# A change to a kernel

A Trainium2 kernel in Tile for eight cores. Each change is traced through the code before it is run; then its result is given, and at the end why.

## The inputs

From the reference program:

~~~python
kernel_name = 'mk_rec_standalone_d1_rec_r8_c379e7'
_drawn_inputs = setup_float32
def setup_float32(seed: int=0):
    np.random.seed(seed)
    _w = jnp.asarray
    def _rec_inputs():
        import jax
        import jax.numpy as jnp
        _rk = jax.random.key(0)
        r_x = -0.000292821 + 1.00034 * jax.random.normal(jax.random.fold_in(_rk, 1), (512, 64, 32), jnp.float32)
        return r_x
    r_x = _rec_inputs()
    def _L0_rec_setup():
        import jax, jax.numpy as jnp
        import numpy as np
        B, F, E = (256, 64, 32)
        H1, H2 = (64, 64)
        def _cin_layer(x0, hidden, W, b, n_fields, h_prev):
            Wr = W.reshape(W.shape[0], n_fields, h_prev)
            z = jnp.einsum('ofh,bef,beh->boe', Wr, x0, hidden) + b[:, None]
            return jax.nn.relu(z)
        key = jax.random.key(0)
        k_x, k_w1, k_b1, k_w2, k_b2 = jax.random.split(key, 5)
        x = jax.random.normal(k_x, (B, F, E), dtype=jnp.float32)
        lim1 = float(np.sqrt(6.0 / (F * F + 2 * H1)))
        W1 = jax.random.uniform(k_w1, (2 * H1, F * F), jnp.float32, -lim1, lim1)
        b1 = jnp.zeros((2 * H1,), jnp.float32)
        lim2 = float(np.sqrt(6.0 / (F * H1 + H2)))
        W2 = jax.random.uniform(k_w2, (H2, F * H1), jnp.float32, -lim2, lim2)
        b2 = jnp.zeros((H2,), jnp.float32)
        return {'x': x, 'W1': W1, 'b1': b1, 'W2': W2, 'b2': b2}
    _L0_rec_all = _L0_rec_setup()
    _L0_rec_in = {k: v for k, v in _L0_rec_all.items() if k in ('W1', 'b1', 'W2', 'b2')}
    del _L0_rec_all
    return {'r_x': r_x, 'L0_rec_W1': _L0_rec_in['W1'], 'L0_rec_b1': _L0_rec_in['b1'], 'L0_rec_W2': _L0_rec_in['W2'], 'L0_rec_b2': _L0_rec_in['b2']}
def setup_float32(seed=0):
    import zlib
    import numpy as np
    out = dict(_drawn_inputs(seed))
    spreads = {'L0_rec_b1': (0.0, 0.1), 'L0_rec_b2': (0.0, 0.1)}
    factors = {}
    for name, (base, spread) in spreads.items():
        noise = np.random.default_rng([zlib.crc32(name.encode()), seed]).standard_normal(out[name].shape)
        drawn = base * np.exp(spread * noise) if base else spread * noise
        out[name] = jnp.asarray(drawn.astype(out[name].dtype))
    for name, factor in factors.items():
        out[name] = (out[name] * factor).astype(out[name].dtype)
    return out
def setup_inputs():
    return {k: jnp.asarray(v).astype(jnp.bfloat16) for k, v in setup_float32(0).items()}
~~~

## The kernel

This version passes the check below.

~~~python
import contextlib
import numpy as np
import ml_dtypes
import concourse.bass as bass
from concourse import mybir
ALU = mybir.AluOpType
AF = mybir.ActivationFunctionType
BF = mybir.dt.bfloat16
F32 = mybir.dt.float32
X_AX = mybir.AxisListType.X
SQ_UV = []
P_UV = [(0, 1), (0, 2), (0, 3), (1, 2), (1, 3), (2, 3)]
SIZES = (16, 16, 16, 16)
NC_ = len(SIZES)
OFF = [sum(SIZES[:c]) for c in range(NC_)]
NP_ = 2 * len(P_UV)
NS = 2 * len(SQ_UV) + 5
L1, L2, L3, LD = NS - 5, NS - 3, NS - 2, NS - 1
NT = NP_ + NS
JMIN = min(v for _, v in P_UV)
NJ = 4 - JMIN
SQ_NAMES = [f"sq{u}{v}{k}" for u, v in SQ_UV for k in range(2)] + ["L1a", "L1b", "L2", "L34", "D"]
ORDER = """
    x0zm x0a i2 xs2 idn S_L1 w1:s cent EF EH Ex3 a0_D:v S_small Ex7 Xb_2 Vx3:v Ex0 Vx7:a xs3 Ey3 pmisc Vx0:v Ex4
    ni Vy3:a s0_L34 Xa_2 Vx4:v s0_L1a a0_L34 Y_2 s0_L1b pr0_03:v a0_L1a Ey2 Ex5 a0_L1b s0_L2 g_L1:v g_L2:p Ey1
    g_L3:v Vy2:a Tq0 gp_23:p Vy1:v Wq0:a TL2 z1_0_L1a Vx5:v WL2:a z1_0_L1b gp_12:p a0_L2 z1_0_L34 gp_03:v Ex1 Y_3
    gp_02:v z1_0_L2 Vx1:a pr0_02:p Td gp_13:v Xb_3 gp_01:v Tp2 Wd pr0_13:v Ex2 Xa_3 Tp0 z1_0_D xs1 Wp2:v Wp0:a
    Ex6 Tp4 x0_2 pr0_12:v Vx6:a pr0_01:p z1_0_p030 z1_0_p020 w2 Wp4:a pr2_12:v z1_0_p031 z1_0_p121 Vx2:a x0_3
    z1_0_p131 pr2_23:v z1_0_p130 z1_0_p021 pr0_23:v z1_2_p231 pr2_01:p z1_0_p120 pr2_02:v z1_0_p010 z1_0_p230
    pr2_03:v z1_0_p011 z1_0_p231 z1_2_p021 pr2_13:v r1_0 z1_2_p121 z1_2_p031 z1_2_p230 Eh0_3 Eh0_0 pr3_03:v
    pr3_12:p Eh0_2 Xb_1 Vh0_0:a Eh0_1 pr3_02:v z1_2_p120 Vh0_3:a Xa_1 z1_2_p030 pr3_23:v Vh0_2:a z1_2_p011 Y_1
    s2_2 a3_D:v Vh0_1:a pr3_01:p s2_0 pr3_13:v x0_1 a2_D:a z1_3_p120 Q0_3:v zb_0 a2_L2 z1_2_p010 z1_2_p131 a2_L1b
    z1_2_p130 z1_2_L2 a2_L34 Q0_0:v z1_2_p020 Q0_7:p z1_2_L1b a2_L1a z1_2_L34 z1_2_D z1_2_L1a Q0_4:v z1_3_p131
    r1_2 s3_2 z1_3_p121 a3_L34 Q0_2:v hs_2 T2 z1_3_p020 W2:a z1_3_L34 a3_L2 z1_3_p231 pr1_12:v z1_3_p030 s1_2
    pr1_23:v s1_0 pr1_03:p z1_1_p120 a1_L1b a1_D:v hl_2 z1_1_p231 Q0_6:v z1_1_p121 a1_L2 z1_1_p230 a1_L1a
    z1_1_L1b z1_1_L2 a1_L34 pr1_13:v z1_1_D z1_1_L1a bc2 pr1_01:p z1_1_p031 pr1_02:v z1_1_p131 z1_1_p130 Q0_5:v
    z1_1_L34 z1_1_p021 z1_1_p020 z1_1_p030 Q2_6:v z1_3_p010 Q2_7:p z1_1_p010 z1_1_p011 z2_0_3 r1_1 Q0_1:v z2_0_0
    hs_1 z2_0_4 Q2_4:v z2_0_1 z2_0_7 Q2_2:v z1_3_L2 z1_3_p011 z1_3_p021 hl_1 Q2_5:p s3_0 Q2_0:v z1_3_p031 a3_L1a
    z1_3_p230 z1_3_D a3_L1b z1_3_L1a Q2_1:v z2_0_2 z1_3_L1b z1_3_p130 Q2_3:v z2_0_6 r1_3 z2_0_5 hs_3 Q1_4:v zb_2
    z2_2_6 r2_0:a Q1_2:p z2_2_0 Q1_3:v z2_2_7 z2_2_3 hl_3 z2_2_2 Q1_1:v z2_2_4 z2_2_1 Q1_6:v z2_2_5 s1 Q1_0:p
    Q1_7:v r2_2:a e_2 e_0 Q1_5:v zb_1 m_2:a s1c:a z2_1_3 m_0:a s1m z2_1_7 s1k:a Q3_6:v z2_1_5 z2_1_4 Q3_1:v
    z2_1_2 bz_2 bz_0 Q3_3:p z2_1_0 Q3_7:v z2_1_6 o_0 z2_1_1 o_2 Q3_4:v zb_3 z2_3_1 r2_1:a e_1 z2_3_6 m_1:a Q3_2:v
    z2_3_4 z2_3_7 Q3_0:v z2_3_2 bz_1 bz_4 z2_3_3 Q3_5:v o_1 z2_3_0 o_4 z2_3_5 r2_3:a e_3 m_3:a bz_3 o_3
""".split()
def input_shard_spec():
    return {"r_x": (("core_a", "core_b", "hbm"), None, None)}
def _pairs():
    sq = [[(8 * a + u + 4 * k, 4 * b + v) for a in range(8) for b in range(16)] for u, v in SQ_UV for k in range(2)]
    l1 = [(4 * k + u, 32 + 4 * kk + u) for u in range(4) for k in range(8) for kk in range(8)]
    l2 = [(32 * g + 4 * k + u, 32 * g + 16 + 4 * kk + u)
          for g in range(2) for u in range(4) for k in range(4) for kk in range(4)]
    l3 = [(16 * g + 4 * k + u, 16 * g + 8 + 4 * kk + u)
          for k in range(2) for u in range(4) for g in range(4) for kk in range(2)]
    l4 = [(8 * g + u, 8 * g + u + 4) for u in range(4) for g in range(8)]
    return sq + [l1[:128], l1[128:], l2, l3 + l4]
def _tables():
    c = np.zeros((128, LD, 64), np.float32)
    for t, prs in enumerate(_pairs()):
        for p, (f, h) in enumerate(prs):
            c[p, t, f] = -1
            c[p, t, h] = -1
    e = np.zeros((128, 4, 16), np.float32)
    for p in range(128):
        for g in range(4):
            e[p, g, 4 * g + p // 32] = 1
    return np.concatenate([c.reshape(128, LD * 64), e.reshape(128, 64)], 1).astype(ml_dtypes.bfloat16)
def _ap(t, off, dims):
    base = t[:, 0:1]
    return bass.AP(base.tensor, base.offset + off, [list(base.ap[0])] + [list(d) for d in dims])
def kernel(tc, ins, outs):
    nc = tc.nc
    x, W1, b1, W2, b2 = (ins[k] for k in ("r_x", "L0_rec_W1", "L0_rec_b1", "L0_rec_W2", "L0_rec_b2"))
    out = outs[0]
    ni_tab = nc.inline_tensor(_tables(), name="ni_tab")
    W = [32 * n for n in SIZES]
    xs = {c: nc.dram_tensor(f"xs{c}", (64, W[c]), BF) for c in range(1, NC_)}
    hs = {c: nc.dram_tensor(f"hs{c}", (64, W[c]), BF) for c in range(1, NC_)}
    DV, PL, AC, PE, SP = nc.vector, nc.gpsimd, nc.scalar, nc.tensor, nc.sync
    ENG = {"a": AC, "v": DV, "p": PL, "s": SP}
    with (
        tc.sbuf_pool(name="one", bufs=1) as one,
        tc.sbuf_pool(name="p3", bufs=3) as p3,
        tc.sbuf_pool(name="qp", bufs=11) as qp,
        tc.psum_pool(name="pa", bufs=5) as pa,
        tc.psum_pool(name="pz", bufs=3) as pz,
        tc.manual_schedule(),
    ):
        x0 = one.tile([128, 2048], BF, name="x0")
        x0z = one.tile([128, W[0]], BF, name="x0z")
        w1 = one.tile([128, 4096], BF, name="w1")
        w2 = one.tile([64, 512], BF, name="w2")
        zz = one.tile([128, 512], BF, name="zz")
        junk = one.tile([128, 1], BF, name="junk")
        w2m = one.tile([128, 256], BF, name="w2m")
        X = [one.tile([128, 8, W[c]], BF, name=f"X{c}") for c in range(NC_)]
        Y = [one.tile([128, NJ, W[c]], BF, name=f"Y{c}") for c in range(NC_)]
        ni = one.tile([128, LD + 1, 64], BF, name="ni")
        bb = one.tile([128, 1], BF, name="bb")
        bias = one.tile([128, 1], F32, name="bias")
        idn = one.tile([128, 128], BF, name="idn")
        i2 = one.tile([128, 64], BF, name="i2")
        EF = one.tile([128, 8, 128], BF, name="EF")
        EH = one.tile([128, 4, 128], BF, name="EH")
        S = one.tile([128, LD, 128], BF, name="S")
        wg = one.tile([128, NT - 1, 128], BF, name="wg")
        w1t = one.tile([128, NT, 128], BF, name="w1t")
        w2t = one.tile([128, 8, 256], BF, name="w2t")
        R1 = one.tile([128, 2048], BF, name="R1")
        b2r = one.tile([1, 64], BF, name="b2r")
        ones = one.tile([1, 128], BF, name="ones")
        ROWS = SIZES + (64,)
        mine = [one.tile([n, 64], BF, name=f"mine{k}") for k, n in enumerate(ROWS)]
        every = [one.tile([n, 8, 64], BF, name=f"every{k}") for k, n in enumerate(ROWS)]
        S1 = one.tile([128, 64], BF, name="S1")
        ps, sq, pr, z1s, z2s, H, Q, R2, cnt = {}, {}, {}, {}, {}, {}, {}, {}, {}
        def bank():
            return pa.tile([128, 512], F32, name="pst", tag="pa")
        def cols(c):
            return slice(32 * OFF[c], 32 * OFF[c] + W[c])
        def evac(eng, dst, src, scale=1.0):
            if eng is AC:
                if scale == 1.0:
                    AC.copy(dst, src)
                else:
                    AC.mul(dst, src, scale)
            elif scale == 1.0:
                DV.tensor_copy(out=dst, in_=src)
            else:
                DV.tensor_scalar(out=dst, in0=src, scalar1=scale, scalar2=None, op0=ALU.mult)
        def xdma(eng, dst, c):
            eng.dma_start(out=dst.rearrange("f (b e) -> f b e", e=32),
                          in_=x[OFF[c]:OFF[c] + SIZES[c]].rearrange("b f e -> f b e"))
        def sel(dst, a, adims, b=None, bdims=None, eng=DV):
            if b is None:
                eng.tensor_copy(out=dst, in_=_ap(i2, a, adims))
            else:
                eng.tensor_tensor(out=dst, in0=_ap(i2, a, adims), in1=_ap(i2, b, bdims), op=ALU.add)
        def consts(n):
            if n == "i2":
                PL.memset(i2[:], 0.0)
                for base in (0, -64):
                    PL.affine_select(out=i2[:], in_=i2[:], compare_op=ALU.not_equal, fill=1.0, base=base,
                                     pattern=[[-1, 64]], channel_multiplier=1)
            elif n == "idn":
                PL.memset(idn[:], 0.0)
                PL.affine_select(out=idn[:], in_=idn[:], compare_op=ALU.not_equal, fill=1.0, base=0,
                                 pattern=[[-1, 128]], channel_multiplier=1)
            elif n == "S_small":
                for g in range(2):
                    sel(S[:, L2, 64 * g:64 * g + 64].rearrange("f (u a b) -> f u a b", u=4, a=4),
                        32 * g, [[1, 4], [4, 4], [0, 4]], 32 * g + 16, [[1, 4], [0, 4], [4, 4]], PL)
                for k in range(2):
                    sel(S[:, L3, 32 * k:32 * k + 32].rearrange("f (u g b) -> f u g b", u=4, g=4),
                        4 * k, [[1, 4], [16, 4], [0, 2]], 8, [[1, 4], [16, 4], [4, 2]], PL)
                sel(S[:, L3, 64:96].rearrange("f (u g) -> f u g", u=4), 0, [[1, 4], [8, 8]], 4, [[1, 4], [8, 8]], PL)
                PL.memset(S[:, L3, 96:128], 0.0)
            elif n == "x0zm":
                DV.memset(x0z[64:128, :], 0.0)
            elif n == "pmisc":
                PL.dma_start(out=bb[:, 0:1], in_=b1[:].unsqueeze(1))
                PL.memset(wg[:, G + L3, 96:128], 0.0)
                PL.memset(w1t[64:128, G + LD, :], 0.0)
                PL.dma_start(out=b2r[:], in_=b2[:].unsqueeze(0))
                PL.memset(ones[:], 1.0)
            elif n == "EH":
                sel(EH[:].rearrange("f j (a b) -> f j a b", a=8), 0, [[1, 4], [0, 8], [4, 16]])
            elif n == "EF":
                sel(EF[:].rearrange("f i (a b) -> f i a b", a=8), 0, [[1, 8], [8, 8], [0, 16]])
            elif n == "S_L1":
                sel(S[:, L1:L1 + 2, :].rearrange("f t (u a b) -> f (t u) a b", u=2, a=8),
                    0, [[1, 4], [4, 8], [0, 8]], 32, [[1, 4], [0, 8], [4, 8]])
            else:
                u, v = int(n[2]), int(n[3])
                k = SQ_UV.index((u, v))
                sel(S[:, 2 * k:2 * k + 2, :].rearrange("f t (a b) -> f t a b", a=8),
                    u, [[4, 2], [8, 8], [0, 16]], v, [[0, 2], [0, 8], [4, 16]])
        G = NP_
        def gather(n, eng):
            def add(dst, a, adims, b, bdims):
                eng.tensor_tensor(out=dst, in0=_ap(w1, a, adims), in1=_ap(w1, b, bdims), op=ALU.add)
            if n == "g_L1":
                add(wg[:, G + L1:G + L1 + 2, :].rearrange("o t (u a b) -> o (t u) a b", u=2, a=8),
                    32, [[65, 4], [256, 8], [4, 8]], 2048, [[65, 4], [4, 8], [256, 8]])
            elif n == "g_L2":
                for g in range(2):
                    add(wg[:, G + L2, 64 * g:64 * g + 64].rearrange("o (u a b) -> o u a b", u=4, a=4),
                        2080 * g + 16, [[65, 4], [256, 4], [4, 4]], 2080 * g + 1024, [[65, 4], [4, 4], [256, 4]])
            elif n == "g_L3":
                for k in range(2):
                    add(wg[:, G + L3, 32 * k:32 * k + 32].rearrange("o (u g b) -> o u g b", u=4, g=4),
                        256 * k + 8, [[65, 4], [1040, 4], [4, 2]], 512 + 4 * k, [[65, 4], [1040, 4], [256, 2]])
                add(wg[:, G + L3, 64:96].rearrange("o (u g) -> o u g", u=4),
                    4, [[65, 4], [520, 8]], 256, [[65, 4], [520, 8]])
            else:
                u, v = int(n[-2]), int(n[-1])
                k = G + 2 * SQ_UV.index((u, v)) if n.startswith("g_") else 2 * P_UV.index((u, v))
                add(wg[:, k:k + 2, :].rearrange("o t (a b) -> o t a b", a=8),
                    64 * u + v, [[256, 2], [512, 8], [4, 16]], 64 * v + u, [[4, 2], [8, 8], [256, 16]])
        def tgroup(n):
            if n == "L2":
                return G + L2, 2
            k = int(n[1:])
            if n[0] == "q":
                return G + 2 * k, min(4, L1 + 2 - 2 * k)
            return 2 * k, min(4, NP_ - 2 * k)
        def transp(n):
            ps[n] = bank()
            t0, m = tgroup(n)
            for k in range(m):
                PE.matmul(ps[n][:, 128 * k:128 * k + 128], lhsT=wg[:, t0 + k, :], rhs=idn[:], start=True, stop=True)
        def transp_evac(n, eng):
            t0, m = tgroup(n)
            evac(eng, w1t[:, t0:t0 + m, :], ps[n][:, 0:128 * m].rearrange("p (t o) -> p t o", t=m),
                 0.5 if t0 >= G else 1.0)
        def diag():
            ps["d"] = bank()
            d = ps["d"][0:64, 0:128]
            PE.matmul(d, lhsT=_ap(w1, 0, [[65, 64]]), rhs=idn[:], start=True, stop=False)
            for t in range(LD):
                PE.matmul(d, lhsT=ni[:, t, :], rhs=w1t[:, G + t, :], start=False, stop=(t == L3))
        def zbank():
            return pz.tile([128, 512], F32, name="z", tag="z")
        def z1_tile(c, n):
            if c not in z1s:
                z1s[c] = zbank()
                cnt["z1", c] = 0
            if n[0] == "p":
                t = 2 * P_UV.index((int(n[1]), int(n[2]))) + int(n[3])
                rhs = pr[c][:, t, 0:W[c]]
            else:
                t = G + SQ_NAMES.index(n)
                rhs = sq[c][:, t - G, 0:W[c]]
            k = cnt["z1", c]
            PE.matmul(z1s[c][:, 0:W[c]], lhsT=w1t[:, t, :], rhs=rhs, start=(k == 0), stop=(k == NT - 1))
            cnt["z1", c] = k + 1
        def zbank():
            return pz.tile([128, 512], F32, name="z", tag="z")
        def z2_bias(c):
            z2s[c] = zbank()
            n = W[c] // 128
            PE.matmul(z2s[c][:, 0:64 * n], lhsT=ones[:], rhs=b2r[:].unsqueeze(1).broadcast_to([1, n, 64]),
                      start=True, stop=False)
            cnt["z2", c] = 0
        def z2_tile(c, i):
            cnt["z2", c] += 1
            for t in range(4):
                for g in range(W[c] // 128):
                    PE.matmul(z2s[c][:, 64 * g:64 * g + 64], lhsT=Q[c, i][:, t, 128 * g:128 * g + 128],
                              rhs=w2t[:, i, 64 * t:64 * t + 64], start=False,
                              stop=(cnt["z2", c] == 8 and t == 3 and g == W[c] // 128 - 1))
        def expand(n):
            ps[n] = bank()
            if n[0] == "h":
                c, t = int(n[1]), int(n[3])
                PE.matmul(ps[n][:, 0:W[c]], lhsT=EH[64:128, t, :], rhs=R1[64:128, cols(c)], start=True, stop=True)
            else:
                lhs = EH if n[0] == "y" else EF
                PE.matmul(ps[n][:, 0:W[0]], lhsT=lhs[:, int(n[1]), :], rhs=x0z[:], start=True, stop=True)
        def expand_evac(n, eng):
            if n[0] == "h":
                c, t = int(n[1]), int(n[3])
                if c not in H:
                    H[c] = p3.tile([128, 4, 512], BF, name="H")
                evac(eng, H[c][:, t, 0:W[c]], ps[n][:, 0:W[c]])
            elif n[0] == "y":
                evac(eng, Y[0][:, int(n[1]) - JMIN, :], ps[n][:, 0:W[0]])
            else:
                evac(eng, X[0][:, int(n[1]), :], ps[n][:, 0:W[0]])
        def s1red():
            ps["s1"] = bank()
            rv = R1[:].rearrange("o (b e) -> o b e", e=32)
            for e in range(32):
                PE.matmul(ps["s1"][:, 0:64], lhsT=idn[:], rhs=rv[:, :, e], start=(e == 0), stop=(e == 31))
        def step(word):
            n, _, e = word.partition(":")
            eng = ENG.get(e)
            if n in ("i2", "idn", "S_small", "pmisc", "EH", "EF", "x0zm") or n.startswith("S_"):
                consts(n)
            elif n == "x0a":
                xdma(SP, x0z[0:64, :], 0)
            elif n == "w1":
                eng.dma_start(out=w1[:], in_=W1[:, :])
            elif n == "ni":
                SP.dma_start(out=ni[:].rearrange("p t f -> p (t f)"), in_=ni_tab[:, :])
            elif n.startswith("xs"):
                xdma(SP, xs[int(n[2:])][:, :], int(n[2:]))
            elif n.startswith("x0_"):
                c = int(n[3:])
                SP.dma_start(out=x0[:, cols(c)], in_=xs[c][:, :].unsqueeze(0).broadcast_to([2, 64, W[c]]))
            elif n.startswith("Y_"):
                c = int(n[2:])
                SP.dma_start(out=Y[c][:].rearrange("p j n -> p (j n)"),
                             in_=xs[c].rearrange("(h j) n -> h (j n)", j=4)[:, W[c] * JMIN:]
                             .unsqueeze(0).broadcast_to([8, 16, W[c] * NJ]))
            elif n.startswith(("Xa_", "Xb_")):
                c, k = int(n[3:]), 4 * int(n[1] == "b")
                SP.dma_start(out=X[c][:, k:k + 4, :].rearrange("p i n -> p (i n)"),
                             in_=xs[c].rearrange("(f i) n -> f (i n)", i=8)[:, W[c] * k:W[c] * (k + 4)]
                             .unsqueeze(1).broadcast_to([8, 16, 4 * W[c]]))
            elif n == "w2":
                SP.dma_start(out=w2[:].rearrange("o (f h) -> o f h", f=8),
                             in_=W2.rearrange("o (f i h) -> o f i h", i=8, h=64)[:, :, bass.ds(SP.partition_id(), 1), :]
                             .rearrange("o f i h -> o f (i h)"))
            elif n.startswith(("Ex", "Ey", "Eh")):
                expand(n[1:])
            elif n.startswith(("Vx", "Vy", "Vh")):
                expand_evac(n[1:], eng)
            elif n.startswith("g"):
                gather(n, eng)
            elif n == "Td":
                diag()
            elif n == "Wd":
                AC.copy(w1t[0:64, G + LD, :], ps["d"][0:64, 0:128])
                AC.copy(bias[:], bb[:])
            elif n == "T2":
                ps[n] = bank()
                for k in range(4):
                    PE.matmul(ps[n][:, 64 * k:64 * k + 64], lhsT=_ap(w2, k, [[4, 128]]), rhs=i2[0:64, :],
                              start=True, stop=True)
            elif n == "W2":
                evac(eng, w2m[:], ps["T2"][:, 0:256])
            elif n == "bc2":
                cc.remote_dma_broadcast_einops(w2t[:], w2m[:], remote_sem=cc.sems[NC_ + 1], repeat="R p f -> S p R f")
                cc.wait_inc(cc.sems[NC_ + 1], 16, acquire=[w2t[:]])
            elif n.startswith("T"):
                transp(n[1:])
            elif n.startswith("W"):
                transp_evac(n[1:], eng)
            elif n.startswith("z1_"):
                z1_tile(int(n[3]), n[5:])
            elif n.startswith("z2_"):
                z2_tile(int(n[3]), int(n[5]))
            elif n.startswith("pr"):
                c, u, v = int(n[2]), int(n[4]), int(n[5])
                if c not in pr:
                    pr[c] = p3.tile([128, NP_, 512], BF, name="pr")
                k = 2 * P_UV.index((u, v))
                eng.tensor_tensor(out=pr[c][:, k:k + 2, 0:W[c]], in0=X[c][:, u:u + 5:4, :],
                                  in1=Y[c][:, v - JMIN:v - JMIN + 1, :].broadcast_to([128, 2, W[c]]), op=ALU.mult)
            elif n.startswith("Q"):
                c, i = int(n[1]), int(n[3])
                Q[c, i] = qp.tile([128, 4, 512], BF, name="Q")
                eng.tensor_tensor(out=Q[c, i][:, :, 0:W[c]],
                                  in0=X[c][:, i, :].unsqueeze(1).broadcast_to([128, 4, W[c]]),
                                  in1=H[c][:, :, 0:W[c]], op=ALU.mult)
            elif n.startswith("r1_"):
                c = int(n[3:])
                AC.activation(out=R1[:, cols(c)], in_=z1s[c][:, 0:W[c]], func=AF.Relu, bias=bias[:])
            elif n.startswith("hs_"):
                c = int(n[3:])
                SP.dma_start(out=hs[c][:, :], in_=R1[64:128, cols(c)])
            elif n.startswith("hl_"):
                c = int(n[3:])
                H[c] = p3.tile([128, 4, 512], BF, name="H")
                SP.dma_start(out=H[c][:, :, 0:W[c]],
                             in_=hs[c].rearrange("(h t) n -> h t n", t=4).unsqueeze(0).broadcast_to([8, 16, 4, W[c]]))
            elif n.startswith("r2_"):
                c = int(n[3:])
                R2[c] = p3.tile([128, 256], BF, name="R2")
                h = W[c] // 2
                if eng is AC:
                    AC.activation(out=R2[c][:, 0:h], in_=z2s[c][:, 0:h], func=AF.Relu)
                else:
                    DV.tensor_scalar(out=R2[c][:, 0:h], in0=z2s[c][:, 0:h], scalar1=0.0, scalar2=None, op0=ALU.max)
            elif n.startswith("zb_"):
                z2_bias(int(n[3:]))
            elif n.startswith("e_"):
                c = int(n[2:])
                ps[n] = bank()
                m = W[c] // 128
                for g in range(m):
                    PE.matmul(ps[n][0:SIZES[c], 0:64], lhsT=ni[:, LD, 16 * g:16 * g + SIZES[c]],
                              rhs=R2[c][:, 64 * g:64 * g + 64], start=(g == 0), stop=(g == m - 1))
            elif n.startswith("m_"):
                c = int(n[2:])
                evac(eng, mine[c][:], ps[f"e_{c}"][0:SIZES[c], 0:64])
            elif n.startswith("bz_"):
                k = int(n[3:])
                cc.remote_dma_broadcast_einops(every[k][:], mine[k][:], remote_sem=cc.sems[k], repeat="R p f -> S p R f")
                cc.wait_inc(cc.sems[k], 16, acquire=[every[k][:]])
            elif n.startswith("o_"):
                k = int(n[2:])
                if k == NC_:
                    SP.dma_start(out=ov[:, :, 0:64], in_=every[k][:])
                else:
                    SP.dma_start(out=ov[OFF[k]:OFF[k] + SIZES[k], :, 64:128], in_=every[k][:])
            elif n == "s1":
                s1red()
            elif n == "s1c":
                evac(eng, S1[:], ps["s1"][:, 0:64])
            elif n == "s1m":
                ps[n] = bank()
                PE.matmul(ps[n][0:64, 0:64], lhsT=S1[:], rhs=idn[:, 0:64], start=True, stop=True)
            elif n == "s1k":
                evac(eng, mine[NC_][:], ps["s1m"][0:64, 0:64])
            elif n.startswith("s0_"):
                t = SQ_NAMES.index(n[3:])
                ps["a", 0, n[3:]] = p = bank()
                PE.matmul(p[:, 0:W[0]], lhsT=S[:, t, :], rhs=x0z[:], start=True, stop=True)
            elif n[0] == "s" and n[1].isdigit():
                c, k = int(n[1]), int(n[3:])
                for t in range(k, min(k + 2, LD)):
                    hf = t % 2
                    ps["a", c, SQ_NAMES[t]] = p = bank()
                    PE.matmul(p[:, 0:W[c]], lhsT=S[64 * hf:64 * hf + 64, t, :],
                              rhs=x0[64 * hf:64 * hf + 64, cols(c)], start=True, stop=True)
            elif n[0] == "a" and n[1].isdigit():
                c, m = int(n[1]), n[3:]
                if c not in sq:
                    sq[c] = p3.tile([128, NS, 512], BF, name="sq")
                dst = sq[c][:, SQ_NAMES.index(m), 0:W[c]]
                if m == "D":
                    src = x0z[:] if c == 0 else x0[:, cols(c)]
                    if eng is AC:
                        AC.activation(out=dst, in_=src, func=AF.Square)
                    else:
                        eng.tensor_tensor(out=dst, in0=src, in1=src, op=ALU.mult)
                    return
                AC.activation(out=dst, in_=ps["a", c, m][:, 0:W[c]], func=AF.Square)
            else:
                raise ValueError(word)
        cc = None
        ov = out.rearrange("(r p) f -> p r f", r=8)
        DV.memset(zz[:], 0.0)
        AC.activation(out=junk[:], in_=zz[:, 0:1], func=AF.Square)
        warm = zbank()
        for _ in range(6):
            PE.matmul(warm[:], lhsT=zz[:, 0:128], rhs=zz[:], start=True, stop=True)
        step("i2")
        step("idn")
        with contextlib.ExitStack() as stack:
            for word in ORDER:
                if word == "cent":
                    cc = stack.enter_context(
                        tc.collective(replica_groups=[list(range(8))], shared_outs=[w2t[:]] + [e[:] for e in every],
                                      sems=NC_ + 2))
                elif word not in ("i2", "idn"):
                    step(word)
~~~

## The check

Each version is built for the chip and then run in the instruction-level simulator with its race detector on. The run must end, and the outputs must be finite and agree with the reference within bounds. A version can fail by a data race, a semaphore race, a deadlock, NaN or inf, wrong values, a read of memory that it has not written, or a refusal by the build. The simulator fills memory that was never written with NaN and refuses most reads of bytes that still belong to an earlier tile. Tile gives a tile its slot at its first write; tiles of one tag take their slots in the order in which the code first writes them, while other ready work may be reordered; a deadlock over slots is found when the kernel is built. The race detector takes semaphore waits and drains, with what follows from them, as order. Queue order serves between TensorE's matmuls and transposes, except in the row-tile case below; on another engine it does not order a compute instruction's write after an earlier compute instruction's read, whatever the distance. It also counts as data races, when nothing orders them, two engines on one PSUM bank and 32-partition quadrant, reads included; two matmuls from different row tiles of one tiling mode into one bank and quadrant; and two Pool instructions in which different Q7 cores both read or both write the same 16 partitions, the cores being counted from each operand's start partition. A wait on an engine's compute instruction covers its earlier compute instructions. Most reads of SBUF or PSUM bytes last written under another tensor's name are refused, padding included.

## Change 1, to the kernel above

~~~diff
--- before.py
+++ after.py
@@ -21,26 +21,27 @@
 NJ = 4 - JMIN
 SQ_NAMES = [f"sq{u}{v}{k}" for u, v in SQ_UV for k in range(2)] + ["L1a", "L1b", "L2", "L34", "D"]
 ORDER = """
-    x0zm x0a i2 xs2 idn S_L1 w1:s cent EF EH Ex3 a0_D:v S_small Ex7 Xb_2 Vx3:v Ex0 Vx7:a xs3 Ey3 pmisc Vx0:v Ex4
-    ni Vy3:a s0_L34 Xa_2 Vx4:v s0_L1a a0_L34 Y_2 s0_L1b pr0_03:v a0_L1a Ey2 Ex5 a0_L1b s0_L2 g_L1:v g_L2:p Ey1
-    g_L3:v Vy2:a Tq0 gp_23:p Vy1:v Wq0:a TL2 z1_0_L1a Vx5:v WL2:a z1_0_L1b gp_12:p a0_L2 z1_0_L34 gp_03:v Ex1 Y_3
-    gp_02:v z1_0_L2 Vx1:a pr0_02:p Td gp_13:v Xb_3 gp_01:v Tp2 Wd pr0_13:v Ex2 Xa_3 Tp0 z1_0_D xs1 Wp2:v Wp0:a
-    Ex6 Tp4 x0_2 pr0_12:v Vx6:a pr0_01:p z1_0_p030 z1_0_p020 w2 Wp4:a pr2_12:v z1_0_p031 z1_0_p121 Vx2:a x0_3
-    z1_0_p131 pr2_23:v z1_0_p130 z1_0_p021 pr0_23:v z1_2_p231 pr2_01:p z1_0_p120 pr2_02:v z1_0_p010 z1_0_p230
-    pr2_03:v z1_0_p011 z1_0_p231 z1_2_p021 pr2_13:v r1_0 z1_2_p121 z1_2_p031 z1_2_p230 Eh0_3 Eh0_0 pr3_03:v
-    pr3_12:p Eh0_2 Xb_1 Vh0_0:a Eh0_1 pr3_02:v z1_2_p120 Vh0_3:a Xa_1 z1_2_p030 pr3_23:v Vh0_2:a z1_2_p011 Y_1
-    s2_2 a3_D:v Vh0_1:a pr3_01:p s2_0 pr3_13:v x0_1 a2_D:a z1_3_p120 Q0_3:v zb_0 a2_L2 z1_2_p010 z1_2_p131 a2_L1b
-    z1_2_p130 z1_2_L2 a2_L34 Q0_0:v z1_2_p020 Q0_7:p z1_2_L1b a2_L1a z1_2_L34 z1_2_D z1_2_L1a Q0_4:v z1_3_p131
-    r1_2 s3_2 z1_3_p121 a3_L34 Q0_2:v hs_2 T2 z1_3_p020 W2:a z1_3_L34 a3_L2 z1_3_p231 pr1_12:v z1_3_p030 s1_2
-    pr1_23:v s1_0 pr1_03:p z1_1_p120 a1_L1b a1_D:v hl_2 z1_1_p231 Q0_6:v z1_1_p121 a1_L2 z1_1_p230 a1_L1a
-    z1_1_L1b z1_1_L2 a1_L34 pr1_13:v z1_1_D z1_1_L1a bc2 pr1_01:p z1_1_p031 pr1_02:v z1_1_p131 z1_1_p130 Q0_5:v
-    z1_1_L34 z1_1_p021 z1_1_p020 z1_1_p030 Q2_6:v z1_3_p010 Q2_7:p z1_1_p010 z1_1_p011 z2_0_3 r1_1 Q0_1:v z2_0_0
-    hs_1 z2_0_4 Q2_4:v z2_0_1 z2_0_7 Q2_2:v z1_3_L2 z1_3_p011 z1_3_p021 hl_1 Q2_5:p s3_0 Q2_0:v z1_3_p031 a3_L1a
-    z1_3_p230 z1_3_D a3_L1b z1_3_L1a Q2_1:v z2_0_2 z1_3_L1b z1_3_p130 Q2_3:v z2_0_6 r1_3 z2_0_5 hs_3 Q1_4:v zb_2
-    z2_2_6 r2_0:a Q1_2:p z2_2_0 Q1_3:v z2_2_7 z2_2_3 hl_3 z2_2_2 Q1_1:v z2_2_4 z2_2_1 Q1_6:v z2_2_5 s1 Q1_0:p
-    Q1_7:v r2_2:a e_2 e_0 Q1_5:v zb_1 m_2:a s1c:a z2_1_3 m_0:a s1m z2_1_7 s1k:a Q3_6:v z2_1_5 z2_1_4 Q3_1:v
-    z2_1_2 bz_2 bz_0 Q3_3:p z2_1_0 Q3_7:v z2_1_6 o_0 z2_1_1 o_2 Q3_4:v zb_3 z2_3_1 r2_1:a e_1 z2_3_6 m_1:a Q3_2:v
-    z2_3_4 z2_3_7 Q3_0:v z2_3_2 bz_1 bz_4 z2_3_3 Q3_5:v o_1 z2_3_0 o_4 z2_3_5 r2_3:a e_3 m_3:a bz_3 o_3
+    x0zm x0a w1:a i2 xs1 idn EF ni S_small EH xs2 S_L1 Ex1 a0_D:v Ex5 Vx1:v Ey2 Vx5:a Ex0 Vy2:a s0_L34 Vx0:v
+    s0_L1b a0_L34 pr0_12:v s0_L2 a0_L1b s0_L1a g_L1:v gp_12:p a0_L2 Ey1 g_L2:v Y_1 Tq0 a0_L1a g_L3:v Ex2 Ey3
+    Wq0:v gp_02:p Xb_1 Vy1:a TL2 Vx2:v z1_0_L1b WL2:a Xa_1 z1_0_L1a Vy3:a Ex4 gp_23:v gp_03:p z1_0_L34 gp_13:v
+    x0_2 Td Vx4:a gp_01:v z1_0_L2 Xb_2 cent pr0_03:v Wd Tp2 Tp0 xs3 Wp2:a Tp4 pr0_13:v Ex6 Wp0:a x0_1 z1_0_p120
+    pmisc pr0_01:v z1_0_p121 Vx6:a Y_2 z1_0_p031 pr0_02:v z1_0_p030 Wp4:a z1_0_p010 Xa_2 pr0_23:v z1_0_p011
+    z1_0_p130 z1_0_p131 z1_0_p020 z1_0_p230 z1_0_p231 z1_0_p021 pr1_23:v pr1_02:p z1_0_D Ex3 pr1_01:v r1_0
+    z1_1_p230 z1_1_p231 Vx3:a pr1_12:v Ex7 Eh0_0 Vx7:a pr1_03:v Eh0_3 pr1_13:p Eh0_1 Vh0_0:a Xa_3 a2_D:v Eh0_2
+    Vh0_3:a z1_1_p021 a1_D:v w2 z1_1_p120 Vh0_1:v Vh0_2:a z1_1_p030 Xb_3 z1_1_p121 Q0_4:v z1_1_p010 z1_1_p020
+    Q0_1:p Y_3 s1_2 x0_3 s1_0 Q0_3:v a1_L34 z1_1_D z1_1_p011 a1_L1a z1_1_L34 a1_L1b z1_1_p130 pr2_01:v zb_0
+    z1_1_p131 a1_L2 z1_1_L1b Q0_5:v z1_1_L1a z1_1_p031 T2 z1_1_L2 pr2_02:v W2:a s2_0 r1_1 pr2_23:p z1_2_p010
+    Q0_7:v a2_L1b z1_2_p011 hs_1 z1_2_D a2_L1a s2_2 Q0_6:v z1_2_L1b a2_L34 z1_2_p021 z1_2_L1a bc2 a2_L2 pr3_01:p
+    z1_2_p230 Q0_0:v a3_D:a z1_2_L34 s3_2 hl_1 s3_0 a3_L2 z1_2_p020 pr3_13:v z1_2_L2 a3_L1a z1_2_p231 pr2_12:p
+    pr2_03:v a3_L1b z2_0_0 pr3_03:v a3_L34 z1_2_p030 z1_2_p031 Q0_2:v z2_0_4 z1_3_L34 pr3_02:p z2_0_6 pr2_13:v
+    z1_2_p120 z1_2_p121 pr3_12:v z1_2_p131 z1_2_p130 Q1_0:v z2_0_1 r1_2 Q1_1:p z2_0_3 hs_2 Q1_3:v z2_0_5 z1_3_L2
+    z1_3_p131 pr3_23:v z1_3_p021 z1_3_p010 z2_0_7 Q1_2:v z1_3_p011 hl_2 z1_3_p130 z1_3_p121 Q1_7:v z1_3_p231
+    z1_3_p020 z1_3_L1a Q1_6:p z1_3_p031 Q1_5:v z1_3_L1b z1_3_p230 z1_3_p120 z2_0_2 Q1_4:v z1_3_p030 r2_0:a z1_3_D
+    e_0 r1_3 zb_2 Q2_1:v zb_1 z2_1_3 m_0:a hs_3 z2_1_0 Q2_3:v z2_1_2 bz_0 Q2_5:p z2_1_1 Q2_4:v z2_1_5 z2_1_6 hl_3
+    z2_1_7 Q2_0:v o_0 z2_1_4 z2_2_1 Q2_6:v r2_1:a z2_2_3 e_1 Q2_7:p z2_2_4 Q2_2:v m_1:a z2_2_6 zb_3 Q3_7:v s1
+    z2_2_0 Q3_5:v s1c:a s1m z2_2_5 s1k:a z2_2_2 Q3_0:v z2_3_5 bz_1 bz_4 Q3_2:p z2_2_7 Q3_4:v o_1 z2_3_7 r2_2:a
+    z2_3_0 o_4 Q3_3:v z2_3_4 e_2 Q3_6:v m_2:a z2_3_3 Q3_1:v bz_2 z2_3_6 z2_3_2 o_2 z2_3_1 r2_3:v e_3 m_3:a bz_3
+    o_3
 """.split()
 def input_shard_spec():
     return {"r_x": (("core_a", "core_b", "hbm"), None, None)}
~~~

### Trace

1. The diff has one hunk, the `ORDER` string.
   - No function body changes, so tiles, pools and shapes are the same. What moves is the order in which the words are issued.
   - `w1:s` becomes `w1:a`, so the load of `w1` goes on the ACT queue.
   - `xs1`, `x0_1`, `Xa_1`, `Xb_1` and `Y_1` move early, and those for chunk 3 move late.
   - `cent` moves from just after `w1` to after `Xb_2`.
   - `pmisc` moves from before `ni` to after `x0_1 z1_0_p120`. It touches `bb`, `wg[:, G + L3, 96:128]`, `w1t[64:128, G + LD, :]`, `b2r` and `ones`.
   - The `T`, `W`, `s`, `a` and `E` words are reshuffled (tag `pa`, 5 banks), as are the `z1_`, `zb_` and `z2_` words (tag `z`, 3 banks).
   - Engine suffixes change on several `V`, `W`, `pr`, `Q`, `gp` and `r2_` words.

2. Constants: `SQ_UV` is empty, so NS = 5, L1 = 0, L2 = 2, L3 = 3 and LD = 4. `P_UV` has six pairs, so NP_ = G = 12 and NT = 17. `wg` has 16 rows of 128 columns, 0 to 15, and G + L3 = 15 is the last.

3. Tag `pa`: does the allocation order ever need a sixth live bank?
   - First trips: `Ex1`, `Ex5` give two live; `Vx1` leaves one; `Ey2` two; `Vx5` one; `Ex0` two; `Vy2` one.
   - Middle: `s0_L1a`, `Ey1`, `Tq0` give three; `a0_L1a` two; `Ex2`, `Ey3` four; `Wq0` three; `Vy1` two; `TL2` three; then `Vx2`, `WL2`, `Vy3` empty it.
   - `s1_2` and `s1_0` hold four banks between them at most, as do `s3_2` and `s3_0`, since `a2_L2` precedes `s3_2`.
   - Last: the `e_`, `s1`, `s1m` banks are each drained by the following `m_`, `s1c`, `s1k`.
   - Five banks suffice, and each drain stands ahead of the next need.

4. Tag `z`: `warm` has no reader.
   - `r1_0` stands before `z1_1_p230`, and `r1_1` before `z1_2_p010`.
   - `z2_0`, `z1_2` and `z1_3` are live together from `z1_3_L34`: three banks of three.
   - `r1_2` frees one; `r2_0` and `r1_3` come before `zb_2` and `zb_1`; `r2_1` comes before `zb_3`. No slot cycle appears.

5. Does `z1_0` still receive seventeen tiles, so that `stop=(k == NT - 1)` falls on the last? L1b, L1a, L34 and L2 make four. Then p120, p121, p031, p030, p010, p011, p130, p131, p020, p230, p231 and p021 make sixteen, and D seventeen. `r1_0` follows D. The count agrees.

6. Are the transposes of the `p` groups fed in time? `Tp2` covers rows 4 to 7, from `gp_03` and `gp_12`, both earlier. `Tp0` covers rows 0 to 3, from `gp_01` and `gp_02`. `Tp4` covers rows 8 to 11, from `gp_13` and `gp_23`. All precede. `pr0_12` reads X rows 1 and 5 and Y row 1, written by `Vx1`, `Vx5` and `Vy2`, all earlier.

7. `w1:a`: the word gives `ENG["a"]`, which is `nc.scalar`. The Trainium skill (DMA: Bandwidth & Descriptors) counts ACT among the hardware-descriptor issuers, and this is a plain copy without a cast, so it is legal. `g_L1` reads `w1` later and follows it by data dependence.

8. `cent` before its users: `cc` is first used in `bc2`, which stands well after `cent`. That closes.

9. `pmisc`: which reads lie between its old and its new place? Its lines are `PL.dma_start(out=bb[:, 0:1], ...)`, `PL.memset(wg[:, G + L3, 96:128], 0.0)`, `PL.memset(w1t[64:128, G + LD, :], 0.0)`, and the fills of `b2r` and `ones`.
   - `ones` and `b2r` are first read by `zb_0`, later than the new place.
   - `w1t[64:128, G + LD, :]` (row 16) is first read by `z1_0_D`, later than the new place. `diag` reads only rows G to G + 3. These two are still in time.

10. The `wg` tail: `TL2` calls `tgroup("L2")`, which returns (G + 2, 2), rows 14 and 15.
    - For k = 1 the loop issues `lhsT=wg[:, t0 + k, :]`, all 128 columns of row 15.
    - Writers of row 15: `g_L3` fills 0:32 and 32:64 in its loop over k, then 64:96. Only `pmisc` fills 96:128.
    - In the new order `TL2` stands right after `Vy1:a`, dozens of words ahead of `pmisc`. The tail is 32 columns by 128 partitions that nothing has written.
    - Could the Pool memset still run first? The read is recorded before the write, so the memset becomes a write after that read and must wait for it. Nothing can bring the zeros forward.

11. Where those values would go: the matmul is `lhsT.T @ idn`, so stationary columns 96 to 127 become output partitions 96 to 127 of the bank's second block. `WL2:a` scales them by 0.5 into `w1t[:, 15, :]`. `z1_0_L34` then contracts over all 128 partitions against `sq[0]`. Its tail there is the square of the `S[:, L3, 96:128]` zeros, but NaN times zero is still NaN, so all of `z1_0` would be spoiled.

12. `bb`: `Wd` runs `AC.copy(bias[:], bb[:])`.
    - `Wd` stands after `pr0_03:v`, and `pmisc` after the later `x0_1 z1_0_p120`. The only writer of `bb` is the Pool DMA in `pmisc`.
    - This read comes before any write of the whole tile. Since a tile takes its slot at its first write, `bb` has no slot yet when it is read.
    - `bias` then feeds every `r1_` activation, and no later word copies it again. This is a second fault from the same move.

13. Weighing: the bank, count and queue changes close, and no unordered access was met. Moving `pmisc` behind `TL2` and `Wd` makes both read memory that nobody has written, in recorded order and so on every schedule. The read itself comes before any NaN in an output, and `bb` may stop matters as soon as the kernel is traced. The forecast is a read of never-written memory, with NaN on the way as the nearest alternative name.

Verdict before the run: it reads memory that it has not written, or goes out of bounds (chance of passing: 2 in 100).

### Result

The version read memory that it had not written, or went out of bounds.

~~~text
concourse.bass_interp.WorkerFailure: Worker process crashed during simulation: 1 (exit code 1), 2 (exit code 1), 3 (exit code 1), 4 (exit code 1), 5 (exit code 1), 6 (exit code 1), 7 (exit code 1), 8 (exit code 1)
Worker 1 raised RuntimeError: Attempt to read data for sbuf tensor wg_134 (id: 29) accessed memory that's partially uninitialized
(The other workers' errors are in this exception's `raised`, and on stderr.)
~~~

## Trying a fix

Step 10 found this fault: `wg_134` is the `wg` that `TL2` reads in row 15, columns 96:128, before `pmisc` fills them. The unprinted `bb` read is step 12's second fault. The repair puts `pmisc` ahead of both `TL2` and `Wd`; one early place serves both.

~~~diff
--- before.py
+++ after.py
@@ -22,9 +22,9 @@
 SQ_NAMES = [f"sq{u}{v}{k}" for u, v in SQ_UV for k in range(2)] + ["L1a", "L1b", "L2", "L34", "D"]
 ORDER = """
-    x0zm x0a w1:a i2 xs1 idn EF ni S_small EH xs2 S_L1 Ex1 a0_D:v Ex5 Vx1:v Ey2 Vx5:a Ex0 Vy2:a s0_L34 Vx0:v
+    x0zm x0a w1:a i2 xs1 idn EF ni S_small EH xs2 S_L1 Ex1 a0_D:v Ex5 Vx1:v Ey2 Vx5:a Ex0 pmisc Vy2:a s0_L34 Vx0:v
     s0_L1b a0_L34 pr0_12:v s0_L2 a0_L1b s0_L1a g_L1:v gp_12:p a0_L2 Ey1 g_L2:v Y_1 Tq0 a0_L1a g_L3:v Ex2 Ey3
     Wq0:v gp_02:p Xb_1 Vy1:a TL2 Vx2:v z1_0_L1b WL2:a Xa_1 z1_0_L1a Vy3:a Ex4 gp_23:v gp_03:p z1_0_L34 gp_13:v
     x0_2 Td Vx4:a gp_01:v z1_0_L2 Xb_2 cent pr0_03:v Wd Tp2 Tp0 xs3 Wp2:a Tp4 pr0_13:v Ex6 Wp0:a x0_1 z1_0_p120
-    pmisc pr0_01:v z1_0_p121 Vx6:a Y_2 z1_0_p031 pr0_02:v z1_0_p030 Wp4:a z1_0_p010 Xa_2 pr0_23:v z1_0_p011
+    pr0_01:v z1_0_p121 Vx6:a Y_2 z1_0_p031 pr0_02:v z1_0_p030 Wp4:a z1_0_p010 Xa_2 pr0_23:v z1_0_p011
     z1_0_p130 z1_0_p131 z1_0_p020 z1_0_p230 z1_0_p231 z1_0_p021 pr1_23:v pr1_02:p z1_0_D Ex3 pr1_01:v r1_0
     z1_1_p230 z1_1_p231 Vx3:a pr1_12:v Ex7 Eh0_0 Vx7:a pr1_03:v Eh0_3 pr1_13:p Eh0_1 Vh0_0:a Xa_3 a2_D:v Eh0_2
~~~

With `pmisc` after `Ex0`, the tail of row 15 and `bb` are written before `TL2` and `Wd`; `ones`, `b2r` and row 16 of `w1t` stay in time. It needs no PSUM bank and its tiles have their own slots. Recounts of the `z1_` and `z2_` tiles and of the eleven `Q` slots close. The remaining risk is a second fault hidden behind the first, for example around `cent`, which now follows the Pool DMAs. A pass is likely. Chance of passing: 90 in 100.

The patched version passed the check.

The pass confirms that `pmisc` after `Ex0` is early enough for `TL2` and `Wd`, and that no second fault lay behind; the patched version was not run on a chip. It cures the fault; `TL2` and `Wd` now wait for the fills that they read. It gives up only the late place of `pmisc`, moving fills not needed until `z1_0_D` and `zb_0` too. Any place between `S_L1` and `TL2` would also put it ahead of both readers.

## Why change 1 failed

The rule is in the check's text: a version can fail by a read of memory that it has not written. Tile orders accesses as the code issues them, so a fill issued after its reader waits for that read and cannot supply it. Before the change, `Ey3 pmisc Vx0:v` stood ahead of `TL2` and of `Wd`, which protected both reads.

On a chip (not run) the tail meets zeros in `S[:, L3, 96:128]` and in `ni`, so leftover finite bits would cancel and NaN or inf bits would not. The same move also makes `Wd` copy `bb` into `bias` before `b1` is loaded, which would give every `r1_` relu an arbitrary bias, so the move harms a chip.

The trace in hindsight. Steps 10 and 12 decided it, and both hold: each names a read that the move of `pmisc` put ahead of its only writer.

Rechecked: seventeen `z1_0` tiles; the `tgroup` rows of `Tp0`, `Tp2` and `Tp4`; bank counts of at most four in tag `pa`. The patched version keeps all of these and passes.

The result settles step 13's open remark that `bb` "may stop matters as soon as the kernel is traced": the build went through, and the simulator stopped on the weights. No run tested the `bb` read alone; the patched version lacks it, since `pmisc` precedes `Wd` there.

To carry over. When a change only reorders issue words, and one word bundles small fills of several tiles, check each fill's place against the first reader of exactly those columns, as with the 32-column tail and the bias source here.
